# A change to a kernel

A Trainium2 kernel in raw Bass. Each change is traced through the code before it is run; then its result is given, and at the end why.

## The inputs

From the reference program:

~~~python
kernel_name = 'mk_gnn_resnorm_d1_gnn_r8_35aaa1'
_drawn_inputs = setup_inputs
def setup_inputs(seed: int=0):
    np.random.seed(seed)
    _w = jnp.asarray
    def _rec_inputs():
        import jax
        import jax.numpy as jnp
        _gk = jax.random.key(seed)
        x = -0.0005121 + 1.001 * jax.random.normal(jax.random.fold_in(_gk, 1), (6250, 64), jnp.float32)
        src = jax.random.randint(jax.random.fold_in(_gk, 2), (200000,), 0, 6250, jnp.int32)
        dst = jax.random.randint(jax.random.fold_in(_gk, 3), (200000,), 0, 6250, jnp.int32)
        _o = jnp.argsort(dst, stable=True)
        src = src[_o]
        dst = dst[_o]
        edge_attr_64 = -9.77346e-05 + 0.999888 * jax.random.normal(jax.random.fold_in(_gk, 12), (200000, 64), jnp.float32)
        return (x, src, dst, edge_attr_64)
    x, src, dst, edge_attr_64 = _rec_inputs()
    def _L0_gnn_setup():
        import jax, jax.numpy as jnp
        import numpy as np
        N_NODES = 6250
        N_EDGES = 100000
        D_EDGE = 64
        D_NODE = 64
        D_IN = 2 * D_EDGE + D_NODE
        D_HID = 256
        D_OUT = 64
        key = jax.random.key(seed)
        ks = jax.random.split(key, 6)
        node_feat = jax.random.normal(ks[0], (N_NODES, D_NODE), dtype=jnp.float32)
        edge_feat = jax.random.normal(ks[1], (N_EDGES, D_EDGE), dtype=jnp.float32)
        senders = jax.random.randint(ks[2], (N_EDGES,), 0, N_NODES, dtype=jnp.int32)
        receivers = jax.random.randint(ks[3], (N_EDGES,), 0, N_NODES, dtype=jnp.int32)
        W1 = jax.random.normal(ks[4], (D_IN, D_HID), dtype=jnp.float32) * (1.0 / np.sqrt(D_IN))
        b1 = jnp.zeros((D_HID,), dtype=jnp.float32)
        W2 = jax.random.normal(ks[5], (D_HID, D_OUT), dtype=jnp.float32) * (1.0 / np.sqrt(D_HID))
        b2 = jnp.zeros((D_OUT,), dtype=jnp.float32)
        return {'node_feat': node_feat, 'edge_feat': edge_feat, 'senders': senders, 'receivers': receivers, 'W1': W1, 'b1': b1, 'W2': W2, 'b2': b2}
    _L0_gnn_all = _L0_gnn_setup()
    _L0_gnn_in = {k: v for k, v in _L0_gnn_all.items() if k in ('W1', 'b1', 'W2', 'b2')}
    del _L0_gnn_all
    return {'x': x, 'src': src, 'dst': dst, 'edge_attr_64': edge_attr_64, 'L0_gnn_W1': _L0_gnn_in['W1'], 'L0_gnn_b1': _L0_gnn_in['b1'], 'L0_gnn_W2': _L0_gnn_in['W2'], 'L0_gnn_b2': _L0_gnn_in['b2']}
def setup_inputs(seed=0):
    import zlib
    import numpy as np
    out = dict(_drawn_inputs(seed))
    spreads = {'L0_gnn_b1': (0.0, 0.355), 'L0_gnn_b2': (0.0, 0.281)}
    factors = {}
    for name, (base, spread) in spreads.items():
        noise = np.random.default_rng([zlib.crc32(name.encode()), seed]).standard_normal(out[name].shape)
        drawn = base * np.exp(spread * noise) if base else spread * noise
        out[name] = jnp.asarray(drawn.astype(out[name].dtype))
    for name, factor in factors.items():
        out[name] = (out[name] * factor).astype(out[name].dtype)
    return out
~~~

## The kernel

This version passes the check below. Parts that the changes do not touch are left out, as marked.

~~~python
from contextlib import ExitStack
import concourse.bass as bass
from concourse import mybir
from concourse.alu_op_type import AluOpType as ALU
N_NODES = 6250
N_EDGES = 200000
D = 64
D_HID = 256
P = 128
EPS = 1e-05
COLS = 16
QUAD = 4
QUADS = COLS // QUAD
CHUNK = P * COLS
N_CHUNKS = -(-N_EDGES // CHUNK)
LAST_EDGES = N_EDGES - (N_CHUNKS - 1) * CHUNK
LAST_PARTS = LAST_EDGES // COLS
PAD = CHUNK - LAST_EDGES
PAIRS = N_CHUNKS // 2
assert N_CHUNKS % 2 == 0 and LAST_EDGES % COLS == 0 and PAD <= LAST_EDGES
OUT_TABLES = 4
TABLE_ROWS = 6400
SPARE = N_NODES
ZERO_TIMES = 5
assert TABLE_ROWS >= N_NODES + P and TABLE_ROWS % P == 0
NT = N_NODES // P
N_TILES = NT + 1
REST = N_NODES - NT * P
GT = 4
assert NT % (2 * GT) == 0
SHARE = 5
SHARE_FROM = COLS - SHARE
GROUP_BLOCKS = 7
GROUP_NODES = GROUP_BLOCKS * P
NODE_GROUPS = -(-N_NODES // GROUP_NODES)
UNITS = 4
SHARE_CHUNKS = N_CHUNKS - 2 - NODE_GROUPS * UNITS
SHARE_PAIRS = SHARE_CHUNKS // 2
UNIT_TILES = SHARE_CHUNKS // UNITS
SLOT_W = 3 * D + 2
OH_BUFS = 6
assert SHARE_CHUNKS % 2 == 0 and SHARE_CHUNKS % UNITS == 0
assert NODE_GROUPS * GROUP_NODES <= TABLE_ROWS
ALL_TABLES = OUT_TABLES + 1
CODE = 0x3000
POW = 60
def build(nc, x, src, dst, edges, w1, b1, w2, b2, consts, out):
    fp32 = mybir.dt.float32
    bf16 = mybir.dt.bfloat16
    i32 = mybir.dt.int32
    i16 = mybir.dt.int16
    ACT = mybir.ActivationFunctionType
    AX = mybir.AxisListType
    fp16 = mybir.dt.float16
    out_tab = nc.dram_tensor("out_tables", (ALL_TABLES * TABLE_ROWS, D), fp32, kind="Internal").ap()
    slot_tab = nc.dram_tensor("slot_tiles", (NODE_GROUPS, P, SHARE_CHUNKS * SLOT_W), bf16, kind="Internal").ap()
    in_tab = nc.dram_tensor("in_table", (TABLE_ROWS, D), fp32, kind="Internal").ap()
    with ExitStack() as ctx:
        def sb(name, shape, dt=fp32):
            return ctx.enter_context(nc.sbuf_tensor(name, shape, dt))
        def ps(name, shape):
            return ctx.enter_context(nc.psum_tensor(name, shape, fp32))
        def sem(name):
            return ctx.enter_context(nc.semaphore(name))
        cst = sb("cst", [P, 3 * P + 3 + GROUP_NODES + 2 * NODE_GROUPS + 1])
        ident = cst[:, 0:P]
        iota = cst[:, P:2 * P]
        weight = cst[:, 2 * P:2 * P + 1]
        unweight = cst[:, 2 * P + 1:2 * P + 2]
        part_no = cst[:, 2 * P + 2:2 * P + 3]
        above = cst[:, 2 * P + 3:3 * P + 3]
        iota_group = cst[:, 3 * P + 3:3 * P + 3 + GROUP_NODES]
        group_first = cst[:, 3 * P + 3 + GROUP_NODES:3 * P + 3 + GROUP_NODES + NODE_GROUPS + 1]
        group_slot = cst[:, 3 * P + 4 + GROUP_NODES + NODE_GROUPS:3 * P + 4 + GROUP_NODES + 2 * NODE_GROUPS]
        iota_h = sb("iota_h", [P, GROUP_NODES], fp16)
        above_bf = sb("above_bf", [P, P], bf16)
        nothing = sb("nothing", [P, 6 * D], bf16)
        ones_bf = sb("ones_bf", [P, P], bf16)
        slot = sb("slot", [P, SHARE_CHUNKS + 1, SHARE])
        share_nodes = sb("share_nodes", [P, SHARE_CHUNKS, SHARE, 2], bf16)
        fullest = sb("fullest", [P, 1])
        spare_row = sb("spare_row", [P, 1])
        ident_bf = sb("ident_bf", [P, P], bf16)
        ones = sb("ones", [P, P])
        zeros = sb("zeros", [P, 1, TABLE_ROWS // P // ZERO_TIMES * D])
        rows_i = [None, sb("rows_i1", [N_CHUNKS, CHUNK], i32)]
        rows_code = [sb(f"rows_code{n}", [N_CHUNKS, CHUNK], i16) for n in range(2)]
        cols_code = [sb(f"cols_code{n}", [P, N_CHUNKS, COLS], i16) for n in range(2)]
        cols_f = [sb(f"cols_f{n}", [P, N_CHUNKS, COLS]) for n in range(2)]
        lowest = sb("lowest", [N_CHUNKS, 1])
        highest = sb("highest", [N_CHUNKS, 1])
        wide = sb("wide", [N_CHUNKS, 1])
        diag = sb("diag", [N_CHUNKS, N_CHUNKS])
        base = sb("base", [P, N_CHUNKS])
        off_base = sb("off_base", [P, N_CHUNKS])
        win_at = sb("win_at", [1, 1 + N_CHUNKS], i32)
        shift = sb("shift", [P, 1])
        flag_i = sb("flag_i", [P, 1], i32)
        feat = [sb(f"feat{b}", [P, COLS, D]) for b in range(2)]
        rest = [sb(f"rest{b}", [P, COLS, D]) for b in range(2)]
        parts = [sb(f"parts{b}", [P, COLS, 1 + SLOT_W], bf16) for b in range(2)]
        iota_bf = sb("iota_bf", [P, P], bf16)
        same = [sb(f"same{b}", [P, QUAD, P], bf16) for b in range(2)]
        onehot = [sb(f"onehot{b}", [P, QUAD, P], bf16) for b in range(2)]
        rel = [sb(f"rel{b}", [P, COLS]) for b in range(2)]
        payload = [sb(f"payload{b}", [P, COLS, D]) for b in range(2)]
        weights = [sb(f"weights{b}", [P, COLS]) for b in range(2)]
        win_sum = [sb(f"win_sum{b}", [P, D]) for b in range(2)]
        aggT = sb("aggT", [2 * D, TABLE_ROWS])
        repeated = sb("repeated", [P, COLS])
        target = [sb(f"target{b}", [P, COLS], i32) for b in range(2)]
        with ExitStack() as early:
            def sb_early(name, shape, dt=fp32):
                return early.enter_context(nc.sbuf_tensor(name, shape, dt))
            rows_i[0] = sb_early("rows_i0", [N_CHUNKS, CHUNK], i32)
            rows_f = [sb_early(f"rows_f{n}", [N_CHUNKS, CHUNK]) for n in range(2)]
            from_group = sb_early("from_group", [P, SHARE_CHUNKS, SHARE, NODE_GROUPS + 1], bf16)
            in_group = sb_early("in_group", [P, SHARE_CHUNKS, SHARE, NODE_GROUPS], bf16)
            before = sb_early("before", [P, SHARE_CHUNKS, SHARE + 1, NODE_GROUPS], bf16)
            place = sb_early("place", [P, SHARE_CHUNKS, SHARE, NODE_GROUPS])
            first_slot = sb_early("first_slot", [P, SHARE_CHUNKS, NODE_GROUPS])
            node_i = sb_early("node_i", [P, SHARE_CHUNKS, SHARE], i32)
            node_hi_i = sb_early("node_hi_i", [P, SHARE_CHUNKS, SHARE], i32)
        with ExitStack() as middle:
            def sb_middle(name, shape, dt=fp32):
                return middle.enter_context(nc.sbuf_tensor(name, shape, dt))
            to_slot = [sb_middle(f"to_slot{b}", [P, SHARE, GROUP_NODES], bf16) for b in range(2)]
            slots_out = [sb_middle(f"slots_out{b}", [P, NODE_GROUPS, SLOT_W], bf16) for b in range(2)]
            slots_in = [sb_middle(f"slots_in{b}", [P, UNIT_TILES, SLOT_W], bf16) for b in range(2)]
            to_node = [sb_middle(f"to_node{k}", [P, GROUP_NODES], bf16) for k in range(OH_BUFS)]
            slot_rel = [sb_middle(f"slot_rel{b}", [P, UNIT_TILES]) for b in range(2)]
            group_sum = sb_middle("group_sum", [P, GROUP_BLOCKS, D])
        with ExitStack() as late:
            def sb_late(name, shape, dt=fp32):
                return late.enter_context(nc.sbuf_tensor(name, shape, dt))
            tabs = [sb_late(f"tabs{b}", [P, ALL_TABLES, GT * D]) for b in range(2)]
            xT = [sb_late(f"xT{b}", [D, GT * P]) for b in range(2)]
            y = sb_late("y", [P, GT, D])
            y_sum = sb_late("y_sum", [P, GT, D])
            hid = [sb_late(f"hid{b}", [P, 2, GT * P]) for b in range(2)]
        room = sb("room", [P, 13700])
        w1io = sb("w1io", [P, D_HID])
        w1x = sb("w1x", [D, D_HID])
        w2s = sb("w2s", [P, 2, 2 * D])
        b1s = sb("b1s", [P, 2])
        b2s = sb("b2s", [P, D])
        xs = sb("xs", [P, N_TILES, D])
        bank = [ps(f"bank{n}", [P, 512]) for n in range(8)]
        ps_nodes = bank[0]
        ps_pay = bank[1]
        ps_win = bank[2]
        ps_winT = bank[3][0:D, 0:P]
        ps_share = bank[4:8]
        s_cst = sem("s_cst")
        s_row = [sem(f"s_row{n}") for n in range(2)]
        s_w = sem("s_w")
        s_x = sem("s_x")
        s_xz = sem("s_xz")
        s_one = sem("s_one")
        s_zero = sem("s_zero")
        s_pad = sem("s_pad")
        s_pre = sem("s_pre")
        s_tp = sem("s_tp")
        s_te = sem("s_te")
        s_b = sem("s_b")
        s_f = [sem(f"s_f{n}") for n in range(2)]
        s_codes = sem("s_codes")
        s_feat = [sem(f"s_feat{b}") for b in range(2)]
        s_hi = sem("s_hi")
        s_rest = sem("s_rest")
        s_mid = sem("s_mid")
        s_lo = sem("s_lo")
        s_nodes = sem("s_nodes")
        s_same = sem("s_same")
        s_hot = sem("s_hot")
        s_rel = sem("s_rel")
        s_pay = sem("s_pay")
        s_quad = sem("s_quad")
        s_ev = sem("s_ev")
        s_wsum = sem("s_wsum")
        s_wT = sem("s_wT")
        s_wadd = sem("s_wadd")
        s_rep = sem("s_rep")
        s_tgt = sem("s_tgt")
        s_free = sem("s_free")
        s_tab = [sem(f"s_tab{k}") for k in range(OUT_TABLES)]
        s_in = sem("s_in")
        s_inl = sem("s_inl")
        s_in_ready = sem("s_in_ready")
        s_inT = sem("s_inT")
        s_ranks = sem("s_ranks")
        s_nodes_in = sem("s_nodes_in")
        s_to_slot = sem("s_to_slot")
        s_slot = sem("s_slot")
        s_slot_ev = sem("s_slot_ev")
        s_slot_out = [sem(f"s_slot_out{b}") for b in range(2)]
        s_slot_in = [sem(f"s_slot_in{b}") for b in range(2)]
        s_slot_rel = sem("s_slot_rel")
        s_to_node = sem("s_to_node")
        s_tile = sem("s_tile")
        s_sums = sem("s_sums")
        s_flush = sem("s_flush")
        s_share_out = sem("s_share_out")
        s_tail = sem("s_tail")
        s_ina = sem("s_ina")
        s_agg = sem("s_agg")
        GROUPS = NT // GT
        x_out = [sb(f"x_out{b}", [P, GT, 2 * D]) for b in range(2)]
        stats = sb("stats", [P, GT, 6])
        mv = sb("mv", [P, GT, 2])
        var_eps = sb("var_eps", [P, GT])
        minus_half = sb("minus_half", [P, GT])
        in_now = sb("in_now", [P, D])
        rstd = sb("rstd", [P, GT])
        s_load = [sem(f"s_load{b}") for b in range(2)]
        s_sum = sem("s_sum")
        s_xg = sem("s_xg")
        s_nt = sem("s_nt")
        s_cat = sem("s_cat")
        s_h = sem("s_h")
        s_relu = sem("s_relu")
        s_o = sem("s_o")
        s_y = sem("s_y")
        s_yb = sem("s_yb")
        s_st = sem("s_st")
        s_ag = sem("s_ag")
        s_mv = sem("s_mv")
        s_rs = sem("s_rs")
        s_ln = sem("s_ln")
        s_out = sem("s_out")
        PRE_FLAG = 25
        W_LOADS = 5
        block = ctx.enter_context(nc.Block())
        class Mode:
            def __init__(self, n, cols=COLS, window=False, share=False, sums=False, only=0):
                self.n, self.cols, self.window, self.share, self.sums, self.only = n, cols, window, share, sums, only
                self.quads = [(QUAD * q, min(QUAD, cols - QUAD * q)) for q in range(-(-cols // QUAD))]
        SHARING = Mode(0, SHARE_FROM, window=True, share=True)
        SUMMING = Mode(0, window=True, sums=True)
        PLAIN = Mode(0, window=True)
        BY_DST = Mode(1)
        SHARE_BY_SRC = Mode(0, only=SHARE_FROM)
        SHARE_QUADS = len(SHARING.quads)
        assert SHARE_QUADS % 2 == 1
        def quad_no(c, mode):
            return SHARE_QUADS * c if mode is SHARING else QUADS * c - (QUADS - SHARE_QUADS) * SHARE_CHUNKS
        def quad_buf(q, b, mode):
            return (b + q) % 2 if mode is SHARING else q % 2
        def main_loop(e, pair, before_group=None, after_group=None):
            with e.Fori(0, SHARE_PAIRS) as i:
                pair(i, SHARING, None)
            with e.Fori(0, NODE_GROUPS) as g:
                if before_group:
                    before_group(g)
                with e.Fori(0, UNITS // 2) as k:
                    pair(g * (UNITS // 2) + k + SHARE_PAIRS, SUMMING, (g, k))
                if after_group:
                    after_group(g)
            pair(PAIRS - 1, PLAIN, None)
        row_view = [v[0:(N_CHUNKS - 1) * CHUNK].rearrange("(c k) -> c k", k=CHUNK) for v in (src, dst)]
        ROUNDS = -(-NODE_GROUPS // 2)
        SLOT_PARTS = [(0, 6), (6, 12), (12, UNIT_TILES)]
        PRE_RANKS = 20
        def unit_tiles(q):
            return range(UNIT_TILES * q // QUADS, UNIT_TILES * (q + 1) // QUADS)
        TB = 5
        TBATCH = [(n, a, min(a + TB, COLS)) for n in range(2) for a in range(0, COLS, TB)]
        BATCHES = len(TBATCH) // 2
        def tiles_of(t, g, lead=0):
            if isinstance(g, int) and g == GROUPS:
                return t[lead + NT * P:lead + (NT + 1) * P, :]
            return t[bass.ds(g * (GT * P) + lead, GT * P), :].rearrange("(p t) d -> p (t d)", t=GT)
        def tiles_in(g):
            return 1 if isinstance(g, int) and g == GROUPS else GT
        def tile_cols(t, g, n):
            return t[:, bass.ds(g * GT, n), :]
        def all_groups(e, group):
            with e.Fori(0, GROUPS // 2 - 2) as j:
                for b in range(2):
                    group(j, 2 * j + b, b)
            for g in range(GROUPS - 4, GROUPS + 1):
                group(g // 2, g, g % 2)
        @block.sync
        def _(e):
            for n, v in enumerate((src, dst)):
                full = (N_CHUNKS - 1) // 16 * 16
                e.dma_start(rows_i[n][0:full, :], row_view[n][0:full, :]).then_inc(s_row[n], 16)
                e.dma_start(rows_i[n][full:N_CHUNKS - 1, :], row_view[n][full:, :]).then_inc(s_row[n], 16)
                last = v[(N_CHUNKS - 1) * CHUNK:N_EDGES].rearrange("(a k) -> a k", a=1)
                e.dma_start(rows_i[n][N_CHUNKS - 1:N_CHUNKS, 0:LAST_EDGES], last).then_inc(s_row[n], 16)
                e.dma_start(rows_i[n][N_CHUNKS - 1:N_CHUNKS, LAST_EDGES:CHUNK],
                            last[:, LAST_EDGES - PAD:LAST_EDGES]).then_inc(s_row[n], 16)
            def load_chunks(pair, first_chunk, last_pair):
                for b in range(2):
                    c = first_chunk + b
                    e.wait_ge(s_rest, c + 1)
                    if last_pair and b == 1:
                        e.wait_ge(s_pad, 1 if first_chunk == N_CHUNKS - 2 else 2)
                        at, parts_of = (N_CHUNKS - 1) * CHUNK, ((0, P // 2), (P // 2, LAST_PARTS))
                    else:
                        at, parts_of = (2 * pair + b) * CHUNK, ((0, P // 2), (P // 2, P))
                    for lo, hi in parts_of:
                        e.dma_start(feat[b][lo:hi, :, :],
# ... lines 304 to 321 left out
            with e.Fori(0, SHARE_PAIRS) as i:
                load_pair(i, SHARING, None)
            with e.Fori(0, NODE_GROUPS) as g:
                with e.Fori(0, UNITS // 2) as k:
                    load_pair(g * (UNITS // 2) + k + SHARE_PAIRS, SUMMING, (g, k))
# ... lines 327 to 338 left out
            def load_group(g, b):
                n = tiles_in(g)
                for k in range(ALL_TABLES):
                    e.dma_start(tabs[b][:, k, 0:n * D], tiles_of(out_tab, g, k * TABLE_ROWS)).then_inc(s_load[b], 16)
            def group(j, g, b):
                if not isinstance(g, int) or g + 2 <= GROUPS:
                    e.wait_ge(s_sum, g + 1)
                    load_group(g + 2, b)
            e.wait_ge(s_agg, 1)
            e.wait_ge(s_share_out, 16 * (NODE_GROUPS + 1))
            e.wait_ge(s_tail, 3)
            load_group(0, 0)
# ... lines 351 to 358 left out
            def clear(table, s):
                e.dma_start(table.rearrange("(p t r) d -> p t (r d)", p=P, t=ZERO_TIMES),
                            zeros[:, :, :].to_broadcast([P, ZERO_TIMES, zeros.shape[2]])).then_inc(s, 16)
# ... lines 362 to 364 left out
            def uses(k, cols):
                return len(range(k, cols, OUT_TABLES))
# ... lines 367 to 390 left out
            def add_pair(i, mode, at):
                for b in range(2):
                    add_chunk(2 * i + b, b, mode)
# ... lines 394 to 407 left out
            def group(j, g, b):
                e.wait_ge(s_ag, g + 1)
                e.nop(nofuse=True)
                e.tensor_tensor(rstd[:, 0:tiles_in(g)], var_eps[:, 0:tiles_in(g)], minus_half[:, 0:tiles_in(g)],
                                ALU.pow).then_inc(s_rs, 1)
                e.wait_ge(s_ln, g + 1)
                if isinstance(g, int) and g == GROUPS:
                    e.dma_start(out[NT * P:N_NODES, :], xs[0:REST, NT, :]).then_inc(s_out, 16)
                else:
                    e.dma_start(tiles_of(out, g), tile_cols(xs, g, GT).rearrange("p r d -> p (r d)")).then_inc(s_out, 16)
# ... lines 418 to 420 left out
        def _(e):
# ... lines 422 to 442 left out
            def split_hi(i, c, b):
                e.wait_ge(s_feat[b], 32 * (i + 1))
                e.wait_ge(s_quad, QUADS * c + 1)
                e.activation(parts[b][:, :, 1:1 + D], feat[b][:, :, :], ACT.Copy).then_inc(s_hi, 1)
            def split_mid(c, b):
                e.wait_ge(s_rest, c + 3)
                e.activation(parts[b][:, :, 1 + D:1 + 2 * D], rest[b][:, :, :], ACT.Copy).then_inc(s_mid, 1)
            def slots(i, c, b, mode, rounds):
                for r in rounds if mode.share else []:
                    if r == 0:
                        e.wait_ge(s_slot_out[b], 32 * (i + 1))
                    e.wait_ge(s_slot, ROUNDS * c + r + 1)
                    n = min(2, NODE_GROUPS - 2 * r)
                    e.activation(slots_out[b][:, 2 * r:2 * r + n, :],
                                 ps_share[r % 2][:, 0:n * SLOT_W].rearrange("p (g w) -> p g w", w=SLOT_W),
                                 ACT.Copy).then_inc(s_slot_ev, 1)
            def chunk(i, c, b, mode, ahead):
                if ahead:
                    split_hi(i + b, c + 1, 1 - b)
                if mode.share:
                    e.activation(parts[b][:, SHARE_FROM:COLS, 1 + 3 * D:1 + SLOT_W],
                                 share_nodes[:, bass.ds(c, 1), :, :].rearrange("p a k w -> p (a k) w"),
                                 ACT.Copy).then_inc(s_nodes_in, 1)
                for q, (t, n) in enumerate(mode.quads):
                    if q < 2:
                        e.wait_ge(s_free, 2 * c + 1 + q)
                    e.wait_ge(s_pay, quad_no(c, mode) + q + 1)
                    quad = ps_pay[:, 0:n * (D + 1)].rearrange("p (t d) -> p t d", d=D + 1)
                    e.activation(payload[b][:, t:t + n, :], quad[:, :, 1:D + 1], ACT.Copy)
                    e.activation(weights[b][:, t:t + n], quad[:, :, 0], ACT.Copy).then_inc(s_ev, 1)
                    if ahead and q == 0:
                        split_mid(c + 1, 1 - b)
                    slots(i, c, b, mode, [q])
                slots(i, c, b, mode, range(len(mode.quads), ROUNDS))
                if mode.share:
                    for lo, hi in ((0, NODE_GROUPS // 2 + 1), (NODE_GROUPS // 2 + 1, NODE_GROUPS)):
                        e.wait_ge(s_slot_ev, ROUNDS * c + -(-hi // 2) + 2)
                        e.dma_start(slot_tab[lo:hi, :, bass.ds(c * SLOT_W, SLOT_W)].rearrange("g p w -> p g w"),
                                    slots_out[b][:, lo:hi, :]).then_inc(s_slot_out[b], 16)
            def chunk_pair(i, mode, at):
                for b in range(2):
                    chunk(i, 2 * i + b, b, mode, mode is not PLAIN or b == 0)
            def store_group(g):
                e.wait_ge(s_flush, g + 2)
                e.dma_start(out_tab[bass.ds(g * GROUP_NODES + OUT_TABLES * TABLE_ROWS, GROUP_NODES), :].rearrange(
                    "(a p) d -> p a d", p=P), group_sum[:, :, :]).then_inc(s_share_out, 16)
            def prologue(pair):
                split_hi(pair, 2 * pair, 0)
                split_mid(2 * pair, 0)
            prologue(0)
            main_loop(e, chunk_pair, after_group=store_group)
            e.wait_ge(s_pre, PRE_FLAG)
            again = e.value_load(flag_i[0:1, 0:1], min_val=0, max_val=1)
            with e.If(again > 0):
                prologue(PAIRS)
                with e.Fori(PAIRS, 2 * PAIRS - 1) as i:
                    chunk_pair(i, BY_DST, None)
                for b in range(2):
                    chunk(2 * PAIRS - 1, 4 * PAIRS - 2 + b, b, BY_DST, b == 0)
                prologue(2 * PAIRS)
                with e.Fori(2 * PAIRS, 2 * PAIRS + SHARE_PAIRS - 1) as i:
                    chunk_pair(i, SHARE_BY_SRC, None)
                for b in range(2):
                    chunk(2 * PAIRS + SHARE_PAIRS - 1, 2 * (2 * PAIRS + SHARE_PAIRS - 1) + b, b, SHARE_BY_SRC, b == 0)
            e.sem_inc(s_tail, 1)
            def out_of_transposes(g, b):
                n = tiles_in(g) * P
                e.wait_ge(s_nt, g + 1)
                e.activation(aggT[D:2 * D, bass.ds(g * (GT * P), n)], bank[b][D:2 * D, 0:n], ACT.Copy)
                e.activation(xT[b][:, 0:n], bank[b][0:D, 0:n], ACT.Copy).then_inc(s_cat, 1)
            def group(j, g, b):
                n = tiles_in(g) * P
                e.wait_ge(s_o, g + 1)
                for m in range(2):
                    e.wait_ge(s_h, 2 * g + m + 1)
                    e.activation(hid[b][:, m, 0:n], bank[4 + m][:, 0:n], ACT.Relu,
                                 bias=b1s[:, m:m + 1]).then_inc(s_relu, 1)
                if not isinstance(g, int) or g < GROUPS:
                    out_of_transposes(g + 1, 1 - b)
            e.wait_ge(s_w, 16 * W_LOADS)
            out_of_transposes(0, 0)
            all_groups(e, group)
        @block.vector
        def _(e):
            steps = [0]
            def step(ins):
                steps[0] += 1
                ins.then_inc(s_pre, 1)
                e.wait_ge(s_pre, steps[0])
            e.memset(zeros[:, :, :], 0.0).then_inc(s_zero, 1)
            e.memset(ones[:, :], 1.0).then_inc(s_one, 1)
            e.memset(xs[96:P, NT, :], 0.0).then_inc(s_xz, 1)
            e.memset(minus_half[:, :], -0.5)
            e.memset(w2s[:, :, D:2 * D], 0.0)
            step(e.memset(win_at[:, :], 0))
            for s, first in ((s_wsum, 1), (s_wadd, 1), (s_rest, 2), (s_y, 2), (s_o, 2), (s_quad, QUADS + 1),
                             (s_tile, 2 * UNIT_TILES + 1), (s_slot_ev, 2), (s_flush, 1), (s_share_out, 16),
                             (s_slot_out[0], 32), (s_slot_out[1], 32)):
                e.sem_inc(s, first)
            e.wait_ge(s_row[0], 64)
            step(e.tensor_scalar(rows_code[0][:, :], rows_i[0][:, :], CODE, None, ALU.add))
            e.wait_ge(s_cst, 16)
            e.tensor_copy(ident_bf[:, :], ident).then_inc(s_one, 1)
            e.tensor_copy(iota_bf[:, :], iota)
            e.tensor_copy(iota_h[:, :], iota_group)
            e.tensor_copy(above_bf[:, :], above)
            e.memset(ones_bf[:, :], 1.0)
            e.memset(slot[:, SHARE_CHUNKS, :], -1.0)
            e.memset(nothing[:, :], 0.0)
            e.memset(before[:, :, 0, :], 0.0).then_inc(s_one, 1)
            for b in range(2):
                e.tensor_copy(parts[b][:, :, 0], weight.to_broadcast([P, COLS])).then_inc(s_one, 1)
            e.tensor_scalar(spare_row[:, :], part_no, float(SPARE), None, ALU.add).then_inc(s_one, 1)
            e.wait_ge(s_row[1], 64)
            step(e.tensor_reduce(lowest[:, :], rows_i[1][:, :], AX.X, ALU.min))
            step(e.tensor_reduce(highest[:, :], rows_i[1][:, :], AX.X, ALU.max))
            step(e.tensor_tensor(wide[:, :], highest[:, :], lowest[:, :], ALU.subtract))
            step(e.tensor_scalar(wide[:, :], wide[:, :], P - 0.5, None, ALU.is_gt))
            step(e.tensor_scalar(diag[:, :], ident[0:N_CHUNKS, 0:N_CHUNKS], lowest[:, 0:1], None, ALU.mult))
            e.wait_ge(s_b, 1)
            step(e.tensor_copy(base[:, :], bank[4][:, 0:N_CHUNKS]))
            step(e.tensor_copy(win_at[:, 1:], bank[4][0:1, 0:N_CHUNKS]))
            step(e.tensor_scalar(shift[:, :], bank[5][:, 0:1], 0.5, None, ALU.is_gt))
            e.wait_ge(s_te, BATCHES)
            e.wait_ge(s_one, 6)
            step(e.tensor_scalar(cols_code[0][:, :, :], cols_f[0][:, :, :], float(CODE), None, ALU.add))
            share = cols_f[0][:, 0:SHARE_CHUNKS, SHARE_FROM:COLS]
            whole = [P, SHARE_CHUNKS * SHARE]
            step(e.tensor_copy(node_i[:, :, :], share))
            step(e.tensor_scalar(node_hi_i[:, :, :], node_i[:, :, :], 0x1F80, None, ALU.bitwise_and))
            e.tensor_copy(share_nodes[:, :, :, 0], node_hi_i[:, :, :])
            e.tensor_tensor(share_nodes[:, :, :, 1], node_i[:, :, :], node_hi_i[:, :, :], ALU.subtract)
            for k in range(SHARE):
                last = e.tensor_tensor(
                    from_group[:, :, k, :],
                    cols_f[0][:, 0:SHARE_CHUNKS, SHARE_FROM + k:SHARE_FROM + k + 1].to_broadcast(
                        [P, SHARE_CHUNKS, NODE_GROUPS + 1]),
                    group_first.rearrange("p (a g) -> p a g", a=1).to_broadcast([P, SHARE_CHUNKS, NODE_GROUPS + 1]),
                    ALU.is_ge)
            step(last)
            step(e.tensor_tensor(in_group[:, :, :, :].rearrange("p c k g -> p (c k) g"),
                                 from_group[:, :, :, 0:NODE_GROUPS].rearrange("p c k g -> p (c k) g"),
                                 from_group[:, :, :, 1:].rearrange("p c k g -> p (c k) g"), ALU.subtract))
            for k in range(SHARE):
                step(e.tensor_tensor(before[:, :, k + 1, :], before[:, :, k, :], in_group[:, :, k, :], ALU.add))
            e.wait_ge(s_ranks, 1)
            ranks = bank[6][:, 0:SHARE_CHUNKS * NODE_GROUPS].rearrange("p (c g) -> p c g", g=NODE_GROUPS)
            step(e.tensor_tensor(first_slot[:, :, :], ranks, group_slot.rearrange("p (a g) -> p a g", a=1).to_broadcast(
                [P, SHARE_CHUNKS, NODE_GROUPS]), ALU.add))
            step(e.tensor_reduce(fullest[:, :], bank[7][:, 0:SHARE_CHUNKS * NODE_GROUPS], AX.X, ALU.max))
            step(e.tensor_scalar(fullest[:, :], fullest[:, :], P + 0.5, None, ALU.is_gt))
            step(e.tensor_tensor(shift[:, :], shift[:, :], fullest[:, :], ALU.max))
            step(e.tensor_copy(flag_i[:, :], shift[:, :]))
            assert steps[0] == PRE_FLAG, steps
            step(e.tensor_scalar(shift[:, :], shift[:, :], float(1 << 14), None, ALU.mult))
            for k in range(SHARE):
                last = e.tensor_tensor(place[:, :, k, :], before[:, :, k, :], first_slot[:, :, :], ALU.add)
            step(last)
            step(e.tensor_tensor(place[:, :, :, :].rearrange("p c k g -> p (c k g)"),
                                 place[:, :, :, :].rearrange("p c k g -> p (c k g)"),
                                 in_group[:, :, :, :].rearrange("p c k g -> p (c k g)"), ALU.mult))
            step(e.tensor_reduce(slot[:, 0:SHARE_CHUNKS, :].rearrange("p c k -> p (c k)"),
                                 place[:, :, :, :].rearrange("p c k g -> p (c k) g"), AX.X, ALU.add))
            step(e.tensor_scalar(slot[:, :, :], slot[:, :, :], shift[:, 0:1], None, ALU.subtract))
            step(e.tensor_scalar(off_base[:, :], base[:, :], shift[:, 0:1], None, ALU.subtract))
            e.wait_ge(s_te, 2 * BATCHES)
            e.wait_ge(s_one, 6)
            def split_rest(c, b):
                e.wait_ge(s_hi, c + 1)
                e.tensor_tensor(rest[b][:, :, :], feat[b][:, :, :], parts[b][:, :, 1:1 + D],
                                ALU.subtract).then_inc(s_rest, 1)
            def split_lo(c, b):
                e.wait_ge(s_mid, c + 1)
                e.tensor_tensor(parts[b][:, :, 1 + 2 * D:1 + 3 * D], rest[b][:, :, :],
                                parts[b][:, :, 1 + D:1 + 2 * D], ALU.subtract).then_inc(s_lo, 1)
            def add_window(c, b, d):
                at = e.value_load(win_at[0:1, bass.ds(d, 1)], min_val=0, max_val=N_NODES)
                e.wait_ge(s_wT, c + 1)
                e.wait_ge(s_wadd, c + 2)
                e.tensor_tensor(aggT[0:D, bass.ds(at, P)], aggT[0:D, bass.ds(at, P)], ps_winT,
                                ALU.add).then_inc(s_wadd, 1)
            def to_slots(c, b, columns):
                for k in columns:
                    last = e.tensor_scalar(to_slot[b][:, k, :], iota_h[:, :],
                                           slot[:, bass.ds(c, 1), k:k + 1].rearrange("p a k -> p (a k)"),
                                           None, ALU.is_equal)
                if SHARE - 1 in columns:
                    last.then_inc(s_to_slot, 1)
            def tiles_to_nodes(u, b, tiles):
                for i in tiles:
                    last_user = i - OH_BUFS
                    if last_user < 0:
                        last_user = max(range(i, UNIT_TILES, OH_BUFS)) - UNIT_TILES
                    e.wait_ge(s_tile, UNIT_TILES * u + last_user + 2 + 2 * UNIT_TILES)
                    e.nop(nofuse=True)
                    e.tensor_scalar(to_node[i % OH_BUFS][:, :], iota_h[:, :], slot_rel[b][:, i:i + 1], None,
                                    ALU.is_equal).then_inc(s_to_node, 1)
            def read_window(c, b):
                e.wait_ge(s_quad, QUADS * c + 5)
                e.tensor_reduce(win_sum[1 - b][:, :], ps_win[:, 0:3 * D].rearrange("p (k d) -> p d k", k=3),
                                AX.X, ALU.add).then_inc(s_wsum, 1)
            def chunk(c, b, d, mode, ahead, group, u):
                if mode.window:
                    e.wait_ge(s_quad, QUADS * c + 1)
                    e.tensor_scalar(rel[b][:, :], cols_f[1][:, bass.ds(d, 1), :].rearrange("p a j -> p (a j)"),
                                    off_base[:, bass.ds(d, 1)], None, ALU.subtract).then_inc(s_rel, 1)
                for q in range(QUADS):
                    e.wait_ge(s_quad, QUADS * c + q + 4)
                    if q < len(mode.quads):
                        t, n = mode.quads[q]
                        e.wait_ge(s_nodes, quad_no(c, mode) + q + 1)
                        own = cols_code[mode.n][:, bass.ds(d, 1), t:t + n].bitcast(bf16).rearrange(
                            "p a (j k) -> p (a j) k", k=1).to_broadcast([P, n, P])
                        e.tensor_tensor(same[quad_buf(q, b, mode)][:, 0:n, :],
                                        ps_nodes[:, 0:n * P].rearrange("p (j k) -> p j k", k=P),
                                        own, ALU.is_equal).then_inc(s_same, 1)
                    if mode.window:
                        if q == 0:
                            e.wait_ge(s_rel, c + 1)
                        for j in range(QUAD):
                            hot = e.tensor_scalar(onehot[q % 2][:, j, :], iota_bf[:, :],
                                                  rel[b][:, QUAD * q + j:QUAD * q + j + 1], None, ALU.is_equal)
                        hot.then_inc(s_hot, 1)
                        if q == 0:
                            read_window(c, b)
                    if mode.share and q > 0:
                        to_slots(c + 1, 1 - b, range(2 * q - 2, min(2 * q, SHARE)))
                    if mode.sums:
                        if q == 0:
                            e.wait_ge(s_slot_in[b], group[1])
                            e.nop(nofuse=True)
                            e.scalar_tensor_tensor(slot_rel[b][:, :], slots_in[b][:, :, 3 * D],
                                                   group_first[:, bass.ds(group[0], 1)], slots_in[b][:, :, 3 * D + 1],
                                                   ALU.subtract, ALU.add).then_inc(s_slot_rel, 1)
                            e.wait_ge(s_slot_rel, u + 1)
                        tiles_to_nodes(u, b, unit_tiles(q))
                    if ahead and q == 0:
                        split_rest(c + 1, 1 - b)
                    if mode.window and q == 1:
                        add_window(c, b, d)
                    if ahead and q == 2:
                        split_lo(c + 1, 1 - b)
                e.wait_ge(s_ev, quad_no(c, mode) + len(mode.quads) + 2)
                e.wait_ge(s_free, 2 * c + 2)
                n = mode.cols
                e.tensor_scalar(repeated[:, 0:n], weights[b][:, 0:n], unweight, 2.5, ALU.mult, ALU.is_ge).then_inc(s_rep, 1)
                e.wait_ge(s_rep, c + 1)
                first = mode.only
                ins = e.scalar_tensor_tensor(target[b][:, first:n], repeated[:, first:n], spare_row[:, 0:1],
                                             cols_f[mode.n][:, bass.ds(d, 1), first:n].rearrange("p a j -> p (a j)"),
                                             ALU.mult, ALU.max)
                if first:
                    ins = e.tensor_copy(target[b][:, 0:first], spare_row[:, 0:1].to_broadcast([P, first]))
                ins.then_inc(s_tgt, 1)
            def pad(c):
                e.wait_ge(s_rest, c + 1)
                e.memset(feat[1][64:P, :, :], 0.0).then_inc(s_pad, 1)
            def chunk_pair(i, mode, at, less=0):
                if mode is PLAIN:
                    pad(2 * i + 1)
                for b in range(2):
                    g, k = at or (0, 0)
                    chunk(2 * i + b, b, 2 * i + b - less, mode, mode is not PLAIN or b == 0,
                          at and (g, (UNITS // 2 * g + k + 1) * 16 * len(SLOT_PARTS)), UNITS * g + 2 * k + b)
            def flush(g):
                e.wait_ge(s_sums, g + 1)
                e.wait_ge(s_share_out, 16 * (g + 1))
                for k in range(4):
                    n = min(2, GROUP_BLOCKS - 2 * k)
                    last = e.tensor_reduce(group_sum[:, 2 * k:2 * k + n, :],
                                           ps_share[k][:, 0:n * 3 * D].rearrange("p (a k d) -> p a d k", k=3, d=D),
                                           AX.X, ALU.add)
                last.then_inc(s_flush, 1)
            def prologue(c):
                split_rest(c, 0)
                split_lo(c, 0)
            prologue(0)
            to_slots(0, 0, range(SHARE))
            main_loop(e, chunk_pair, after_group=flush)
            read_window(N_CHUNKS, 0)
            add_window(N_CHUNKS, 0, N_CHUNKS)
            again = e.value_load(flag_i[0:1, 0:1], min_val=0, max_val=1)
            with e.If(again > 0):
                e.tensor_scalar(rows_code[1][:, :], rows_i[1][:, :], CODE, None, ALU.add).then_inc(s_codes, 1)
                e.tensor_scalar(cols_code[1][:, :, :], cols_f[1][:, :, :], float(CODE), None, ALU.add).then_inc(s_codes, 1)
                e.wait_ge(s_codes, 2)
                prologue(2 * PAIRS)
                with e.Fori(PAIRS, 2 * PAIRS - 1) as i:
                    chunk_pair(i, BY_DST, None, N_CHUNKS)
                pad(4 * PAIRS - 1)
                for b in range(2):
                    chunk(4 * PAIRS - 2 + b, b, N_CHUNKS - 2 + b, BY_DST, b == 0, None, 0)
                prologue(4 * PAIRS)
                with e.Fori(2 * PAIRS, 2 * PAIRS + SHARE_PAIRS - 1) as i:
                    chunk_pair(i, SHARE_BY_SRC, None, 2 * N_CHUNKS)
                for b in range(2):
                    c = 2 * (2 * PAIRS + SHARE_PAIRS - 1) + b
                    chunk(c, b, c - 2 * N_CHUNKS, SHARE_BY_SRC, b == 0, None, 0)
                e.wait_ge(s_wadd, N_CHUNKS + 3)
                with e.Fori(0, N_TILES) as i:
                    e.wait_ge(s_inT, i + 1)
# ... lines 744 to 749 left out
            def sum_tables(j, g, b):
                n = tiles_in(g)
                e.tensor_copy(x_out[b][:, 0:n, 0:D], tile_cols(xs, g, n)).then_inc(s_xg, 1)
                e.wait_ge(s_load[b], 16 * ALL_TABLES * (j + 1))
                e.tensor_reduce(x_out[b][:, 0:n, D:2 * D],
                                tabs[b][:, :, 0:n * D].rearrange("p k (r d) -> p r d k", d=D),
                                AX.X, ALU.add).then_inc(s_sum, 1)
# ... lines 757 to 793 left out
        def _(e):
# ... lines 795 to 809 left out
            e.wait_ge(s_pre, PRE_RANKS)
            counts = before[:, :, SHARE, :]
            e.matmul(bank[6][:, 0:SHARE_CHUNKS * NODE_GROUPS], above_bf[:, :], counts, start=True, stop=True)
            e.matmul(bank[7][:, 0:SHARE_CHUNKS * NODE_GROUPS], ones_bf[:, :], counts, start=True, stop=True).then_inc(s_ranks, 1)
            e.wait_ge(s_te, 2 * BATCHES)
            e.wait_ge(s_pre, PRE_FLAG)
            def window_to_columns(c, b):
                e.wait_ge(s_wsum, c + 2)
                e.wait_ge(s_wadd, c + 2)
                e.nop(nofuse=True)
                e.transpose(ps_winT, win_sum[1 - b][:, :], ident).then_inc(s_wT, 1)
            def spread(d, q, n):
                row = ident_bf[0:N_CHUNKS, bass.ds(d, 1)].to_broadcast([N_CHUNKS, P])
                v = rows_code[n][:, :].bitcast(bf16).rearrange("c (p q j) -> c q j p", q=QUADS, j=QUAD)
                e.matmul(ps_nodes[:, :], row, v[:, q, :, :], start=True, stop=True).then_inc(s_nodes, 1)
            def slot_round(c, b, r):
                e.wait_ge(s_slot_ev, ROUNDS * c + r + 1)
                if r == 0:
                    e.wait_ge(s_to_slot, c + 1)
                    e.wait_ge(s_nodes_in, c + 1)
                for g in range(2 * r, min(2 * r + 2, NODE_GROUPS)):
                    o = g % 2 * SLOT_W
                    for k in range(SHARE):
                        last = e.matmul(ps_share[r % 2][:, o:o + SLOT_W], to_slot[b][:, k, g * P:(g + 1) * P],
                                        parts[b][:, SHARE_FROM + k, 1:], start=(k == 0), stop=(k == SHARE - 1))
                last.then_inc(s_slot, 1)
            def sum_tile(u, b, i):
                e.wait_ge(s_to_node, UNIT_TILES * u + i + 1)
                for a in range(GROUP_BLOCKS):
                    last = e.matmul(ps_share[a // 2][:, a % 2 * 3 * D:(a % 2 + 1) * 3 * D],
                                    to_node[i % OH_BUFS][:, a * P:(a + 1) * P], slots_in[b][:, i, 0:3 * D],
                                    start=False, stop=False)
                last.then_inc(s_tile, 1)
            def zero_sums(g):
                e.wait_ge(s_flush, g + 1)
                e.wait_ge(s_slot_ev, ROUNDS * SHARE_CHUNKS + 2)
                for k in range(4):
                    e.matmul(ps_share[k][:, 0:6 * D], nothing[:, 0:P], nothing[:, :], start=True, stop=False)
            def end_sums(g):
                for k in range(4):
                    last = e.matmul(ps_share[k][:, 0:6 * D], nothing[:, 0:P], nothing[:, :], start=False, stop=True)
                last.then_inc(s_sums, 1)
# ... lines 852 to 889 left out
            def chunk_pair(i, mode, at, less=0):
                g, k = at or (0, 0)
                for b in range(2):
                    chunk(2 * i + b, b, 2 * i + b - less, mode, UNITS * g + 2 * k + b, mode is not PLAIN or b == 0)
# ... lines 894 to 910 left out
            def transposes(g, b):
                e.wait_ge(s_sum, g + 1)
                e.wait_ge(s_xg, g + 1)
                n = tiles_in(g)
                for t in range(n):
                    last = e.transpose(bank[b][:, t:n * P:n], x_out[b][:, t, :], ident)
                last.then_inc(s_nt, 1)
            def hidden(g, b):
                n = tiles_in(g)
                e.wait_ge(s_cat, g + 1)
                for m in range(2):
                    if not isinstance(g, int) or g > 0:
                        e.wait_ge(s_relu, 2 * g + m - 1)
                    h = bank[4 + m][:, 0:n * P]
                    e.matmul(h, w1io[:, m * P:(m + 1) * P], aggT[:, bass.ds(g * (GT * P), n * P)],
                             start=True, stop=False)
                    e.matmul(h, w1x[:, m * P:(m + 1) * P], xT[b][:, 0:n * P], start=False, stop=True).then_inc(s_h, 1)
# ... lines 928 to 947 left out
def kernel(x, src, dst, edge_attr_64, L0_gnn_W1, L0_gnn_b1, L0_gnn_W2, L0_gnn_b2):
# ... lines 949 to 952 left out
    consts = np.concatenate([np.eye(P, dtype=np.float32), np.tile(part.T, (P, 1)),
                             np.exp2(POW - part), np.exp2(part - POW), part, (part < part.T),
                             np.tile(np.arange(GROUP_NODES), (P, 1)),
                             np.tile(np.arange(NODE_GROUPS + 1) * GROUP_NODES, (P, 1)),
                             np.tile(np.arange(NODE_GROUPS) * P, (P, 1))], axis=1).astype(np.float32)
# ... lines 958 to 961 left out
    args = [nc.dram_tensor(k, v.shape, mybir.dt.from_np(v.dtype), kind="ExternalInput").ap()
            for k, v in arrays.items()]
    out = nc.dram_tensor("out", (N_NODES, D), mybir.dt.float32, kind="ExternalOutput").ap()
# ... lines 965 to 968 left out
~~~

## The check

Each version is built for the chip and then run in the instruction-level simulator with its race detector on. The run must end, and the outputs must be finite and agree with the reference within bounds. A version can fail by a data race, a semaphore race, a deadlock, NaN or inf, wrong values, a read of memory that it has not written, or a refusal by the build. The simulator fills memory that was never written with NaN and refuses most reads of bytes that still belong to an earlier tile. The race detector takes semaphore waits and drains, with what follows from them, as order. Queue order serves between TensorE's matmuls and transposes, except in the row-tile case below; on another engine it does not order a compute instruction's write after an earlier compute instruction's read, whatever the distance. It also counts as data races, when nothing orders them, two engines on one PSUM bank and 32-partition quadrant, reads included; two matmuls from different row tiles of one tiling mode into one bank and quadrant; and two Pool instructions in which different Q7 cores both read or both write the same 16 partitions, the cores being counted from each operand's start partition. A wait on an engine's compute instruction covers its earlier compute instructions. Most reads of SBUF or PSUM bytes last written under another tensor's name are refused, padding included.

## Change 1, to the kernel above

~~~diff
--- before.py
+++ after.py
@@ -30,6 +30,7 @@
 assert NT % (2 * GT) == 0
 SHARE = 5
 SHARE_FROM = COLS - SHARE
+SLOTS = P
 GROUP_BLOCKS = 7
 GROUP_NODES = GROUP_BLOCKS * P
 NODE_GROUPS = -(-N_NODES // GROUP_NODES)
@@ -138,7 +139,10 @@
             y = sb_late("y", [P, GT, D])
             y_sum = sb_late("y_sum", [P, GT, D])
             hid = [sb_late(f"hid{b}", [P, 2, GT * P]) for b in range(2)]
-        room = sb("room", [P, 13700])
+        share_edges = SHARE_CHUNKS * SHARE
+        sb("room", [P, 3 * CHUNK + share_edges * (NODE_GROUPS + 1) // 2 + share_edges * NODE_GROUPS // 2
+                    + SHARE_CHUNKS * (SHARE + 1) * NODE_GROUPS // 2 + share_edges * NODE_GROUPS
+                    + SHARE_CHUNKS * NODE_GROUPS + 2 * share_edges])
         w1io = sb("w1io", [P, D_HID])
         w1x = sb("w1x", [D, D_HID])
         w2s = sb("w2s", [P, 2, 2 * D])
@@ -590,7 +594,7 @@
             step(e.tensor_tensor(first_slot[:, :, :], ranks, group_slot.rearrange("p (a g) -> p a g", a=1).to_broadcast(
                 [P, SHARE_CHUNKS, NODE_GROUPS]), ALU.add))
             step(e.tensor_reduce(fullest[:, :], bank[7][:, 0:SHARE_CHUNKS * NODE_GROUPS], AX.X, ALU.max))
-            step(e.tensor_scalar(fullest[:, :], fullest[:, :], P + 0.5, None, ALU.is_gt))
+            step(e.tensor_scalar(fullest[:, :], fullest[:, :], SLOTS + 0.5, None, ALU.is_gt))
             step(e.tensor_tensor(shift[:, :], shift[:, :], fullest[:, :], ALU.max))
             step(e.tensor_copy(flag_i[:, :], shift[:, :]))
             assert steps[0] == PRE_FLAG, steps
~~~

### Trace

1. Hunks, in order.
 - A module constant `SLOTS = P` is added; it touches no buffer.
 - `room = sb("room", [P, 13700])` becomes `sb("room", [P, ...])` with a computed width. `share_edges` is a new Python name, and the handle `room` is dropped. This touches the SBUF placement of `w1io`, `w1x`, `w2s`, `b1s`, `b2s`, `xs`, and later `x_out`, `stats` and the rest.
 - The comparison constant on `fullest` becomes `SLOTS + 0.5`.

2. Constants. `N_CHUNKS` = ceil(200000/2048) = 98. `NODE_GROUPS` = ceil(6250/896) = 7. `SHARE_CHUNKS` = 98 - 2 - 28 = 68. `UNIT_TILES` = 17, `SLOT_W` = 194, and `share_edges` = 68*5 = 340.

3. Width of `room`. The terms are 3*2048 = 6144, 340*8//2 = 1360, 340*7//2 = 1190, 68*6*7//2 = 1428, 340*7 = 2380, 68*7 = 476 and 2*340 = 680. The sum is 13658 fp32 words, or 54632 bytes. The old width was 13700 words, 54800 bytes. The reservation shrinks by 168 bytes, so total SBUF use cannot grow.

4. Does the smaller reservation still cover the `early` set? In bytes:
 - `rows_i0` and two `rows_f`: 3*8192 = 24576.
 - `from_group`: 68*5*8*2 = 5440.
 - `in_group`: 68*5*7*2 = 4760.
 - `before`: 68*6*7*2 = 5712.
 - `place`: 68*5*7*4 = 9520.
 - `first_slot`: 68*7*4 = 1904.
 - `node_i` and `node_hi_i`: 2*1360 = 2720.

 The total is 54632, equal to the new width byte for byte. Each floor division is exact: 2720, 2380 and 2856 are all even. No element is lost to rounding.

5. Does it cover `middle`? `to_slot` is 2*5*896*2 = 17920. `slots_out` is 2*7*194*2 = 5432. `slots_in` is 2*17*194*2 = 13192. `to_node` is 6*896*2 = 10752, `slot_rel` is 136 and `group_sum` is 1792. The total is 49224, which leaves 5408 bytes.

6. Does it cover `late`? `tabs` 10240, `xT` 4096, `y` 1024, `y_sum` 1024 and `hid` 8192 give 24576. It fits easily.

7. Could gaps between the early tensors push `node_hi_i` past the end? If each start were rounded to 32 bytes, `in_group` would add 8, and `before`, `place`, `first_slot` and `node_i` 16 each. That is 72 bytes before the end of `node_hi_i`, whose data would end at 54704. `room` would round to 54656, so 48 bytes would fall on `w1io`. The old slack of 168 bytes absorbed that; the new one does not. The printed lines show no rounding in `sb_early`. The Trainium skill's SBUF page requires only that an operand start at a multiple of its element size. All early sizes are multiples of 4, so a dense layout meets that rule with no gap. The danger depends on builder behaviour that is not shown; it stays a risk and is not a finding.

8. If the layout is dense, do the moved tensors stay legal? Everything after `room` moves down by 168 bytes, a multiple of 4 and of 8. `w1io`, `w1x`, `w2s`, `b1s`, `b2s`, `xs` and `x_out` are fp32, so their alignment holds. The `xs` tail is still written under its own name by `e.memset(xs[96:P, NT, :], 0.0)`, and the weight loads still name their own tensors.

9. Is the dropped handle a lifetime problem? `sb` calls `ctx.enter_context(nc.sbuf_tensor(...))`, so the reservation lives until `ctx` closes, whether or not the result is bound. No printed line reads `room`. `share_edges` collides with no printed name, and `share` on the Vector engine is a different one.

10. The threshold. `SLOTS + 0.5` is 128 + 0.5 = 128.5, identical to `P + 0.5`. The instruction is still a `tensor_scalar` with an immediate on `fullest`, wrapped in `step`. The number of steps is unchanged, so `assert steps[0] == PRE_FLAG` and `e.wait_ge(s_pre, PRE_RANKS)` keep their meaning. `flag_i` receives the same value, so the `If(again > 0)` branch is taken exactly as before.

11. Reuse of early bytes by the middle set is as before. Both sets still start at the same base below `room`, and no wait or instruction moved. Parts of `chunk`, `kernel` and the loads are left out, but no hunk edits a wait or access there.

12. Weighing. The threshold edit has the same value, and the reservation equals the sum of the early tensors exactly. The riskiest access is the write of the last bytes of `node_hi_i` by the `bitwise_and` step, directly below `w1io`. The sum 54632 = 54632 closes it for a dense layout, with padding between tensors as the remaining doubt. If padding exists, the first failure would be a race or foreign read on `w1io`. The forecast is a pass.

Verdict before the run: it passes the check (chance of passing: 70 in 100).

### Result

The version failed with a data race.

~~~text
RaceCondition: Single-core race (core 0)
WRITE(node_hi_i) without proper synchronization with prior op WRITE(w1io) that updates s_w to 16, but this WRITE only waited on s_w >= 0. The prior op is SDMA packets on HWDGE queue of Activation (qActDynamicHW) engines 0,1,2,3,4,5,6,7,8,9,10,11,12,13,14,15 (#1 on engine 0).
Prior Instruction I-1962 : ACT DMACopy out=[dt.float32@w1io_set:[[256, 128], [1, 256]]] in=[dt.float32@in_w1_set:[[256, 128], [1, 256]]] queue=qActDynamicHW mode=Copy oob_is_err=True cce_op=AluOpType.bypass single_packet=False ant_dge_precooked=True  update:S[s_w]+=16
Current Instruction I-2756 : DVE TensorScalarPtr wait:S[s_pre]>=12 out=[dt.int32@node_hi_i_set:[[340, 128], [1, 340]]] in=[dt.int32@node_i_set:[[340, 128], [1, 340]], 8064] op0=AluOpType.bitwise_and reverse0=False op1=AluOpType.bypass reverse1=False apply_transpose=False is_tensor_scalar_addr=False is_scalar_tensor_tensor=False is_tensor_tensor_scan=False negate_second_output=False  update:S[s_pre]++1
~~~

## Trying a fix

Step 7 names this fault. With 32-byte rounding, `node_hi_i` ends at 54704, past `room` at 54656; the DVE write waits on `s_pre` >= 12, not on `s_w`, which the DMA into `w1io` raises to 16. `room` must include each tensor's padding.

~~~diff
--- before.py
+++ after.py
@@ -141,7 +141,9 @@
             hid = [sb_late(f"hid{b}", [P, 2, GT * P]) for b in range(2)]
         share_edges = SHARE_CHUNKS * SHARE
-        sb("room", [P, 3 * CHUNK + share_edges * (NODE_GROUPS + 1) // 2 + share_edges * NODE_GROUPS // 2
-                    + SHARE_CHUNKS * (SHARE + 1) * NODE_GROUPS // 2 + share_edges * NODE_GROUPS
-                    + SHARE_CHUNKS * NODE_GROUPS + 2 * share_edges])
+        early_bytes = [4 * CHUNK] * 3 + [
+            2 * share_edges * (NODE_GROUPS + 1), 2 * share_edges * NODE_GROUPS,
+            2 * SHARE_CHUNKS * (SHARE + 1) * NODE_GROUPS, 4 * share_edges * NODE_GROUPS,
+            4 * SHARE_CHUNKS * NODE_GROUPS, 4 * share_edges, 4 * share_edges]
+        sb("room", [P, sum(-(-size // 32) * 8 for size in early_bytes)])
         w1io = sb("w1io", [P, D_HID])
         w1x = sb("w1x", [D, D_HID])
~~~

Rounding each early size up to 32 bytes gives 54720 bytes, or 13680 words, so `node_hi_i` ends at 54704, below `w1io`. The reservation stays under the old 54800 bytes, so space is no new risk, and the middle and late sets are smaller. The remaining doubt is the rounding unit: with 64 bytes, `node_hi_i` would end at 54800 and still overlap. No wait or instruction changes, so a pass is likely. Chance of passing: 90 in 100.

The patched version passed the check.

The pass confirms that counting each early tensor's padding keeps `node_hi_i` off `w1io`; the patched version was not run on a chip. It cures the fault without adding order. The exact sum of bare sizes is given up, but `room` is still computed and 80 bytes below the old 54800. The 64-byte doubt falls away: that rounding would have overlapped again. The `SLOTS` hunk was not tested alone, and its value is unchanged.

## Why change 1 failed

`room` must reserve what the `early` set occupies with padding, because `w1io` is allocated after it. The overlap follows from the code's sizes and the two runs, the missing order from the message. The old slack kept the tensors apart.

A chip can be harmed too (not run). The overlap is 48 bytes, the first 12 weights of `w1io` in each partition. `w1io` is read much later by `hidden`, so if its DMA lands before the write of `node_hi_i`, masked node numbers replace those weights. If it lands between that write and the reads of `node_hi_i` that fill `share_nodes`, weights replace node numbers.

The trace in hindsight. Step 7 went wrong. It computed this very overlap and saw that the old slack had absorbed it. It then set the case aside with "The printed lines show no rounding in `sb_early`", taking the element-alignment rule, which only says what start is legal, as if it described where the allocator places tensors. Step 12 repeated that with "closes it for a dense layout".

The code showed enough for doubt. The five tensors before `node_hi_i` named in that step have sizes that are not multiples of 32, and the hunk removed all 168 bytes of slack. The printed helper does not promise dense placement. Nor was it asked whether anything orders the Vector writes after the load of `w1io`; no printed Vector line before `node_hi_i` waits on `s_w`.

Step 8 gives its shift of 168 bytes for a dense layout; under 32-byte rounding it is 160. The patched version reserves 54720 bytes, a multiple of 32, so under that rounding it moves `w1io` by 96 bytes from its place before the change. The byte sums in steps 3 to 6 are right.

To carry over. When a reservation that shields overlaid SBUF tensors is cut to the exact sum of their sizes, recount it with each tensor's start rounded up to the allocator's unit. Where nothing orders the accesses to the overlapping bytes, zero slack over the bare sizes is safe only where placement is known to be dense, or where the rounded starts still leave the last tensor's end below the tensor allocated next.
